# A change to a kernel

A Trainium2 kernel in raw Bass. Each change is traced through the code before it is run; then its result is given, and at the end why.

## The inputs

From the reference program:

~~~python
kernel_name = 'mk_xattn_ffn_d4_seqx_r8_81a8c9'
~~~

The reference program's inputs, by name, type and shape:

~~~text
x: float32 [8, 128, 512]
ctx_4096: float32 [8, 128, 512]
itok_BxS2_0_2047: int32 [8, 128]
mask_1x1xSxS2_ff0: float32 [1, 1, 128, 128]
L0_xattn_Wq: float32 [512, 512]
L0_xattn_Wk: float32 [512, 128]
L0_xattn_Wv: float32 [512, 128]
L0_xattn_Wo: float32 [512, 512]
L0_ffn_gate_t: int32 [1792, 512]
L0_ffn_up_t: int32 [1792, 512]
L0_ffn_down_t: int32 [512, 1792]
L0_ffn_gate_s: float32 [1792]
L0_ffn_up_s: float32 [1792]
L0_ffn_down_s: float32 [512]
L1_xattn_Wq: float32 [512, 4096]
L1_xattn_Wk: float32 [512, 1024]
L1_xattn_Wv: float32 [512, 1024]
L1_xattn_Wo: float32 [4096, 512]
L1_xattn_q_norm_w: float32 [128]
L1_xattn_k_norm_w: float32 [128]
L1_ffn_router_w: float32 [8, 512]
L1_ffn_router_b: float32 [8]
L1_ffn_A: float32 [8, 16, 512]
L1_ffn_Bm: float32 [8, 512, 16]
L2_xattn_Wq: float32 [512, 512]
L2_xattn_Wk: float32 [512, 128]
L2_xattn_Wv: float32 [512, 128]
L2_xattn_Wo: float32 [512, 512]
L2_ffn_W_gate: float32 [512, 8]
L2_ffn_b_gate: float32 [8]
L2_ffn_W_e: float32 [8, 512, 512]
L2_ffn_b_e: float32 [8, 512]
L3_xattn_q_proj_w: float32 [4096, 512]
L3_xattn_k_proj_w: float32 [1024, 512]
L3_xattn_v_proj_w: float32 [1024, 512]
L3_xattn_o_proj_w: float32 [512, 4096]
L3_xattn_q_norm_w: float32 [128]
L3_xattn_k_norm_w: float32 [128]
L3_ffn_base_w: float32 [512, 512]
L3_ffn_base_b: float32 [512]
L3_ffn_A: float32 [64, 512]
L3_ffn_B: float32 [16, 512, 64]
L3_ffn_router_w: float32 [16, 512]
~~~

## The kernel

This version passes the check below. Parts that the changes do not touch are left out, as marked.

~~~python
from contextlib import ExitStack
import numpy as np
import concourse.bass as bass
from concourse import mybir
F32 = mybir.dt.float32
F16 = mybir.dt.float16
BF16 = mybir.dt.bfloat16
I32 = mybir.dt.int32
U32 = mybir.dt.uint32
ALU = mybir.AluOpType
ACT = mybir.ActivationFunctionType
AXX = mybir.AxisListType.X
P = 128
B = 8
S = 128
T = B * S
# ... lines 17 to 19 left out
HPG = 4
# ... lines 21 to 24 left out
UNITS = B * G
# ... lines 26 to 41 left out
for _name, _n in (("ident", P), ("max_head", HPG), ("max_chunk", G), ("iota", 16), ("gate_s", FC), ("up_s", FC),
                  ("down_s", D), ("q1", 1), ("k1", 1), ("q3", 1), ("k3", 1), ("router1_b", 8),
                  ("router2_b", 8), ("base_b", D), ("mask", S)):
# ... lines 45 to 133 left out
TILES, LATE = (2, 1), (0, 1)
# ... lines 135 to 143 left out
def wide_loads(n, s):
    return [k for k in sorted(WIDE_LOADS[n]) if min(WIDE_LOADS[n][k], UNITS - 1) == s]
DOWN_LATE = [(FP - 1) * B - 2, (FP - 1) * B - 1, FP * B - 4, FP * B - 3, FP * B - 2, FP * B - 1]
DOWN_BANK = [0, 1, 2, 3, 1, 2]
def down_link(r):
    first = (FP - 1) * B
    return r if r < first - 2 or r >= first + 4 else r + 4 if r < first else r - 2
LN_GROUPS = [[(0, FIRST), (FIRST, B)], [(0, 4), (4, 6), (6, 7), (7, 8)], [(0, 4), (4, 8)]] + [[(0, FIRST), (FIRST, B)]] * 2 + \
            [[(0, 4), (4, 6), (6, 7), (7, 8)]] + [[(0, 2), (2, 4), (4, 6), (6, 8)]] + [[(0, FIRST), (FIRST, B)]]
def flow_link(n, g):
    return 0 if n == 2 else 1 + g
def ln_link(n, g):
    return sum(len(t) for t in LN_GROUPS[:n]) + g
def build(nc, ins, out):
    ctx = ExitStack()
    with ctx:
        def sb(name, shape, dt):
            return ctx.enter_context(nc.sbuf_tensor(name, [P] + shape, dt))
        def sem(name):
            return ctx.enter_context(nc.semaphore(name))
        x = sb("x", [B, D], F32)
        xn = sb("xn", [2, D], F32)
        xnT_hi, xnT_lo = sb("xnT_hi", [DC, T], F16), sb("xnT_lo", [DC, T], F16)
        ctxT_hi, ctxT_lo = sb("ctxT_hi", [DC, T], F16), sb("ctxT_lo", [DC, T], F16)
        const = sb("const", [NCONST], F32)
        expert_b = sb("expert_b", [8, D], F32)
        wgate2 = sb("wgate2", [DC * 8], F32)
        wgate2_hi, wgate2_lo = sb("wgate2_hi", [DC * 8], F16), sb("wgate2_lo", [DC * 8], F16)
        pos = sb("pos", [B], I32)
        raw = sb("raw", [2, QKV], F32)
        wa_hi, wa_lo = sb("wa_hi", [2, QKV], F16), sb("wa_lo", [2, QKV], F16)
        wo_hi, wo_lo = sb("wo_hi", [2, WOUT], F16), sb("wo_lo", [2, WOUT], F16)
        stats = sb("stats", [B, 6], F32)
        mv = sb("mv", [B, 2], F32)
        ln_log, ln_r0, ln_t, ln_r = (sb(n, [B], F32) for n in ("ln_log", "ln_r0", "ln_t", "ln_r"))
# ... lines 179 to 192 stand in the diff
        sq_hi, sq_lo = qT_hi[:, 0, :], qT_lo[:, 0, :]
        ones16 = sb("ones16", [1], F16)
        sumsq = sb("sumsq", [2], F32)
        rms_log, rms_r0, rms_t, rms_a = (sb(n, [6], F32) for n in ("rms_log", "rms_r0", "rms_t", "rms_a"))
        rms_r = sb("rms_r", [8, 6], F32)
        rawmax = sb("rawmax", [HPG], F32)
        total = sb("total", [2, HPG], F32)
        inv_total = sb("inv_total", [2, HPG], F32)
        w_comb = sb("w_comb", [2], F32)
        masked = sb("masked", [HPG * S], F32)
        bd_hi, bd_lo = sb("bd_hi", [2, 4 * HPG * S], F16), sb("bd_lo", [2, 4 * HPG * S], F16)
        qh_hi, qh_lo = bd_hi, bd_lo
        ctx_raw = [t[:, :, :].rearrange("p a b -> p (a b)").bitcast(F32) for t in (bd_hi, bd_lo)]
        rope_ab = sb("rope_ab", [2, D], F32)
        rope_a, rope_b = rope_ab[:, 0, :], rope_ab[:, 1, :]
        ropek_a, ropek_b = sb("ropek_a", [P], F32), sb("ropek_b", [P], F32)
        posf = sb("posf", [B], F32)
        angle, turns, red = (sb(n, [B, 2, 8], F32) for n in ("angle", "turns", "red"))
        trig = sb("trig", [B, 2, 8], F32)
        cosw, sinw = sb("cosw", [B, ND], F32), sb("sinw", [B, ND], F32)
        inv_total_n = sb("inv_total_n", [2, 16], F32)
        negmax_n = sb("negmax_n", [32], F32)
        hid = sb("hid", [2, D], F32)
        hid_flat = hid[:, :, :].rearrange("p a b -> p (a b)")
        ident_16, ident_b = sb("ident_16", [P], F16), sb("ident_b", [P], BF16)
        chunk_rows = sb("chunk_rows", [G, P], BF16)
        max_parts = sb("max_parts", [P], BF16)
        max_slots = max_parts[:, :].rearrange("p (m z h t) -> p z t m h", m=2, z=2, t=2)[:, 0]
        qst = bd_hi
        bd_flat = bd_lo[:, :, :].rearrange("p a b -> p (a b)")
        kst = bd_flat[:, 0:2048].rearrange("p (a c m t) -> p a c m t", a=2, c=4, m=2)
        max_rows = bd_flat[:, 2048:3072].bitcast(BF16).rearrange("p (a b) -> p a b", a=2)
        q_parts = hid_flat[:, :].bitcast(F16)
        p16 = hid_flat[:, :].bitcast(F16)
        def p_part(part, h, tiles):
            at = part * tiles * HPG * S
            return p16[:, at:at + tiles * HPG * S].rearrange("p (j h t) -> p j h t", j=tiles, h=HPG)[:, :, h, :]
        def p_turned_slot(s, tiles):
            return 0 if tiles == 2 else s % 2 * 2 * HPG * S
        def p_turned_part(s, part, j, tiles):
            at = p_turned_slot(s, tiles) + (part * tiles + j) * HPG * S
            return pT_flat[:, at:at + HPG * S]
        k_parts = squares[:, 0:256].bitcast(F16)
# ... lines 236 to 243 left out
        on = masked
# ... lines 245 to 270 left out
        def kv_bank(u):
            return bank[(KV, PT0)[u % 2]]
# ... lines 273 to 277 left out
            return bank[(Q, KV, S0)[b % 3] if n in (1, 5) and b < 6 else 4 + b % 4]
        def gate_unit(v):
            j, ch, hf = v // 4, v // 2 % 2, v % 2
            return (j, hf, ch) if j in (0, FP - 1) else (j, ch, hf)
        def down_bank(r):
            return bank[DOWN_BANK[DOWN_LATE.index(r)] if r in DOWN_LATE else 4 + r % 4]
        def s_bank(b, g):
            return bank[(S0, KV, PT0, PT1)[g % 4] if b == 0 else (S0, KV)[g % 2]]
        def o_bank(t):
            return bank[(S1, O, Y)[t % 3]]
        def halves16(q):
            return bank[q][:, :].bitcast(F16)
        def c(name):
            a, b = COLS[name]
            return const[:, a:b]
        ident = c("ident")
        def landed(k, p):
            src = raw[:, k % 2, 0:ITEMS[k][2]]
            if not ITEMS[k][5] and ITEMS[k][0] != "w_ffn0d":
                src = src.bitcast(I32)
            return src[:, piece_of(k, p)], WSCALE if ITEMS[k][5] else 1.0
        def split_to(k, p):
            hi, lo = (wa_hi, wa_lo) if ITEMS[k][3] == "qkv" else (wo_hi, wo_lo)
            return hi[:, ITEMS[k][4] % 2, piece_of(k, p)], lo[:, ITEMS[k][4] % 2, piece_of(k, p)]
        x_loaded = [sem(f"x_loaded{i}") for i in range(4)]
        const_loaded, expert_b_loaded, pos_loaded, wgate2_loaded = (
            sem(n) for n in ("const_loaded", "expert_b_loaded", "pos_loaded", "wgate2_loaded"))
        ctx_loaded = [sem(f"ctx_loaded{i}") for i in range(2)]
        raw_loaded = [sem(f"raw_loaded{i}") for i in range(2)]
        hi_split, split_done = sem("hi_split"), sem("split_done")
        ctx_hi_split, ctx_split, wgate2_split = sem("ctx_hi_split"), sem("ctx_split"), sem("wgate2_split")
        qkv_used, out_used = sem("qkv_used"), sem("out_used")
        w_comb_ready = sem("w_comb_ready")
        ln_stats = sem("ln_stats")
        ln_aggr, ln_est, ln_act, ln_newton, ln_shift, ln_norm, ln_T, ln_hi, ln_lo = (
            sem(n) for n in ("ln_aggr", "ln_est", "ln_act", "ln_newton", "ln_shift", "ln_norm", "ln_T", "ln_hi", "ln_lo"))
# ... lines 314 to 320 stand in the diff
            sem("w_" + n) for n in ("masked", "rowmax", "max", "inv", "meank", "meanq", "newton", "vlo", "plo",
                                    "qlo", "klo", "olo", "y"))
        (nb_projq, nb_proj, nb_turn_a, nb_turn_b, nb_turn_k, nb_maxT, nb_oT, nb_out) = (
            sem("nb_" + n) for n in ("projq", "proj", "turn_a", "turn_b", "turn_k", "maxT", "oT", "outp"))
        (ng_scores, ng_turned, ng_attn) = (sem("ng_" + n) for n in ("scores", "turned", "attn"))
        (nb_vhi, nb_qhi, nb_khi, nb_qst_a, nb_kst, nb_ohi, ng_exp) = (
            sem(n) for n in ("nb_vhi", "nb_qhi", "nb_khi", "nb_qst_a", "nb_kst", "nb_ohi", "ng_exp"))
        (nb_vlo, nb_rope_q, nb_rope_k, nb_qlo, nb_klo, nb_qst_b, nb_max_hi, nb_max_lo, nb_max_rows, nb_inv, nb_on, nb_olo,
         nb_y, ng_max) = (
            sem(n) for n in ("nb_vlo", "nb_rope_q", "nb_rope_k", "nb_qlo", "nb_klo", "nb_qst_b", "nb_max_hi", "nb_max_lo",
                             "nb_max_rows", "nb_inv", "nb_on", "nb_olo", "nb_y", "ng_max"))
        n_consts, nb_qn, nb_kn, nb_qparts, nb_kparts, ng_plo = (
            sem(n) for n in ("n_consts", "nb_qn", "nb_kn", "nb_qparts", "nb_kparts", "ng_plo"))
        angles, sines = sem("angles"), sem("sines")
        f0_gu, f0_y, f0_silu, f0_hid, f0_split, down_scaled, f0_add = (
            sem("f0_" + n) for n in ("gu", "y", "silu", "hid", "split", "down_scaled", "add"))
        f0_split_hi = sem("f0_split_hi")
        rt_z, rt_copy, rt_step, rt_exp, rt_done = (sem("rt_" + n) for n in ("z", "copy", "step", "exp", "done"))
        mx_mixed, mx_T, mx_hi, mx_lo, mx_y, mx_add, base_b_added = (
            sem("mx_" + n) for n in ("mixed", "T", "hi", "lo", "y", "add", "base_b_added"))
        e_y, e_tmp, e_relu, e_add = (sem("e_" + n) for n in ("y", "tmp", "relu", "add"))
        stored = sem("stored")
        block = ctx.enter_context(nc.Block())
        @block.sync
        def _(sp):
            sp.dma_start(pos[:, :], ins["pos"]).then_inc(pos_loaded, 16)
            for q in range(4):
                sp.dma_start(x[:, 2 * q:2 * q + 2, :], ins["x"][:, 2 * q:2 * q + 2, :]).then_inc(x_loaded[q], 16)
            sp.dma_start(raw[:, 0, :], ins["w_qkv0"][0]).then_inc(raw_loaded[0], 16)
            sp.dma_start(const[:, :], ins["const"]).then_inc(const_loaded, 16)
            def load(k, name, i):
                dst = raw[:, k % 2, 0:ITEMS[k][2]]
                if not ITEMS[k][5]:
                    dst = dst.bitcast(I32)
                sp.dma_start(dst, ins[name][i]).then_inc(raw_loaded[k % 2], 16)
            for h in range(2):
                sp.dma_start(ctx_raw[h], ins["ctxT"][h]).then_inc(ctx_loaded[h], 16)
            def load_item(k):
                name, i = ITEMS[k][0:2]
                if k >= 2:
                    sp.wait_ge(split_done, k - 1)
                load(k, name, i)
            def turn_probs(n, s):
                U = n * UNITS + s
                runs = HPG * TILES[n]
                if U:
                    sp.wait_ge(w_attn, U if n == 0 else max(U - 1, UNITS))
                at = p_turned_slot(s, TILES[n])
                sp.wait_ge(w_phi, U + 1)
                sp.dma_start_transpose(pT_flat[:, at:at + runs * S].rearrange("p (r t) -> p r t", r=runs),
                                       p16[:, 0:runs * S]).then_inc(w_turned_hi, 16)
                at += runs * S
                sp.wait_ge(w_plo, U + 1)
                sp.dma_start_transpose(pT_flat[:, at:at + runs * S].rearrange("p (r t) -> p r t", r=runs),
                                       p16[:, runs * S:2 * runs * S]).then_inc(w_turned, 16)
            for k in range(1, FIRST_LOAD[0]):
                load_item(k)
                if k == 2:
                    sp.dma_start(expert_b[:, :, :], ins["expert_b"]).then_inc(expert_b_loaded, 16)
                    sp.dma_start(wgate2[:, :], ins["wgate2"]).then_inc(wgate2_loaded, 16)
            def turn_keys(n, u):
                U = n * UNITS + u
# ... lines 383 to 398 stand in the diff
                    for k in range(FIRST_LOAD[0] + len(WIDE_LOADS[0]), FIRST_LOAD[1]):
                        load_item(k)
            sp.wait_ge(mx_add, 2 * B)
            sp.dma_start(out, x[:, :, :]).then_inc(stored, 16)
            sp.wait_ge(stored, 16)
        @block.gpsimd
        def _(pool):
            def ones(n):
                pool.memset(vn_hi[:, :, :, ND], 1.0)
                pool.memset(vn_lo[:, :, :, ND], 0.0)
                pool.memset(bd_flat[:, 0:2048], 0.0)
                pool.wait_ge(ln_T, (4 * n + 1) * B)
                for m in range(2):
                    pool.memset(k_part_slots[:, 3, m], 0.0)
                    op = pool.memset(q_part_slots[:, 3, m], 0.0)
                op.then_inc(n_consts, 1)
            def roped_q(b):
                pool.wait_ge(nb_rope_q, b + 1)
                if b:
                    pool.wait_ge(nb_qparts, b)
                pool.tensor_tensor(qn[:, :], rope_a, rope_b, ALU.add).then_inc(nb_qn, 1)
            def roped_k(b):
                pool.wait_ge(nb_rope_k, b + 1)
                if b:
                    pool.wait_ge(nb_kparts, b)
                pool.tensor_tensor(kn[:, 0:P], ropek_a[:, :], ropek_b[:, :], ALU.add).then_inc(nb_kn, 1)
            def q_lo(b):
                pool.wait_ge(nb_qhi, b + 1)
                pool.tensor_tensor(q_part_slots[:, 1], qn[:, :].rearrange("p (m c d) -> p m c d", m=2, d=ND),
                                   q_part_slots[:, 0], ALU.subtract).then_inc(nb_qparts, 1)
            def k_lo(b):
                pool.wait_ge(nb_khi, b + 1)
                pool.tensor_tensor(k_part_slots[:, 2], kn[:, 0:P].rearrange("p (m c d) -> p m c d", m=2, d=ND),
                                   k_part_slots[:, 0], ALU.subtract).then_inc(nb_kparts, 1)
            def max_lo(n, b):
                BB = n * B + b
                pool.wait_ge(nb_max_hi, BB + 1)
                pool.tensor_tensor(max_slots[:, 1], negmax_n[:, :].rearrange("p (m h) -> p m h", m=2), max_slots[:, 0],
                                   ALU.subtract).then_inc(nb_max_lo, 1)
            def probs_lo(n, j):
# ... lines 439 to 443 left out
                pool.tensor_tensor(lo, p32, hi, ALU.subtract).then_inc(ng_plo, 1)
# ... lines 445 to 470 left out
            for h in range(2):
                pool.wait_ge(ctx_hi_split, h + 1)
                pool.tensor_tensor(ctxT_lo[:, :, h * 512:(h + 1) * 512], ctx_raw[h].rearrange("p (c t) -> p c t", c=DC),
                                   ctxT_hi[:, :, h * 512:(h + 1) * 512], ALU.subtract).then_inc(ctx_split, 1)
# ... lines 475 to 481 left out
            pool.tensor_tensor(wgate2_lo[:, :], wgate2[:, :], wgate2_hi[:, :], ALU.subtract).then_inc(wgate2_split, 1)
# ... lines 483 to 489 left out
        def _(pe):
# ... lines 491 to 498 left out
            def tok(b):
                return slice(b * S, (b + 1) * S)
# ... lines 501 to 525 left out
            def narrow(n, name, filler):
# ... lines 527 to 531 left out
                def proj_q(b, half):
                    if half == 0:
# ... lines 534 to 536 left out
                    mm = passes(bank[Q][:, :], [(xnT_hi[:, k, tok(b)], xnT_lo[:, k, tok(b)], wqh[:, k, :], wql[:, k, :])
                                                for k in (2 * half, 2 * half + 1)], start=half == 0, stop=half == 1)
                    if half == 1:
# ... lines 540 to 551 left out
                def turn_q(b, half):
                    BB = n * B + b
                    if half == 0:
# ... lines 555 to 566 left out
                    for t in range(8):
                        at = (8 * half + t) * P
                        mm = pe.transpose(halves16((Q, KV)[half])[:, t * P:(t + 1) * P], q_parts[:, at:at + P], ident_16[:, :])
                    mm.then_inc((nb_turn_a, nb_turn_b)[half], 1)
# ... lines 571 to 609 left out
                def attend(j):
# ... lines 611 to 624 left out
                    for h in range(HPG):
                        at = (g % 4 * HPG + h) * (ND + 1)
                        mm = passes(o_bank(2 * b + g // 4)[:, at:at + ND + 1],
                                    [(hi[:, h * S:(h + 1) * S], lo[:, h * S:(h + 1) * S], vh, vl)])
# ... lines 629 to 634 left out
                def out_proj(b, half):
                    if half == 0:
# ... lines 637 to 641 left out
                    mm = passes(o_bank(2 * b + 1)[:, :], [(oT_hi[:, k * P:(k + 1) * P], oT_lo[:, k * P:(k + 1) * P],
                                                           wh[:, k, :], wl[:, k, :]) for k in (2 * half, 2 * half + 1)],
                                start=half == 0, stop=half == 1)
                    if half == 1:
                        mm.then_inc(nb_out, 1)
                    if half == 1 and b == B - 1:
# ... lines 648 to 745 left out
                    mm.then_inc(f0_y, 1)
                    if b == B - 1 and j < FP - 1:
                        pe.wait_ge(f0_y, down_link(r) + 1)
                        pe.sem_inc(out_used, 1)
                pe.wait_ge(ln_lo, B + 6)
                gate_up(1, (0,))
                pe.wait_ge(nb_y, B)
                turn_tile(1, 7)
                gate_up(1, (1,))
                for v in range(2, 4 * FP - 1):
                    if v == 2:
                        pe.wait_ge(ln_lo, 2 * B)
                    gate_up(v)
                    if v >= 4:
                        down_proj(v // 4 - 1, 2 * (v % 4))
                        down_proj(v // 4 - 1, 2 * (v % 4) + 1)
                    if v % 4 == 3:
                        pe.wait_ge(f0_gu, v + 1)
                        pe.sem_inc(qkv_used, 1)
                last = FP - 1
                for b in range(4):
                    down_proj(last, b)
                gate_up(4 * FP - 1)
                down_proj(last - 1, 6)
                down_proj(last - 1, 7)
                down_proj(last, 4)
                turn_tile(2, 0)
                turn_tile(2, 1)
                down_proj(last, 5)
                turn_tile(2, 2)
                turn_tile(2, 3)
                down_proj(last, 6)
                down_proj(last, 7)
                pe.wait_ge(f0_gu, 4 * FP)
                pe.sem_inc(qkv_used, 1)
            def wide(n, ln, name, tiles):
# ... lines 782 to 788 stand in the diff
                    for h in range(HPG):
# ... lines 790 to 796 stand in the diff
                    if s >= 0:
                        pe.wait_ge(w_vlo, U + 1)
                        pe.wait_ge(w_klo, U + 1)
                    wkh = wa_hi[:, sl, 2048:QKV].rearrange("p (c n) -> p c n", c=DC)
                    wkl = wa_lo[:, sl, 2048:QKV].rearrange("p (c n) -> p c n", c=DC)
                    for j in range(tiles):
                        sh, sl_ = (ctxT_hi, ctxT_lo) if j == 0 else (xnT_hi, xnT_lo)
                        mm = passes(kv_bank(s)[:, j * 256:(j + 1) * 256],
                                    [(sh[:, k, tok(b)], sl_[:, k, tok(b)], wkh[:, k, :], wkl[:, k, :]) for k in range(DC)])
                    mm.then_inc(w_kvproj, 1)
                def attend(U, s):
                    pe.wait_ge(w_vlo, U)
                    pe.wait_ge(w_turned_hi, 16 * U)
                    pe.wait_ge(w_turned, 16 * U)
                    if s >= 2:
                        pe.wait_ge(w_olo, U - 1)
                    v = (s - 1) % 4
                    mm = passes(bank[O][:, :], [(v_hi[:, v, j * P:(j + 1) * P], v_lo[:, v, j * P:(j + 1) * P],
                                                 p_turned_part(s - 1, 0, j, tiles), p_turned_part(s - 1, 1, j, tiles))
                                                for j in range(tiles)])
                    mm.then_inc(w_attn, 1)
                def project_q(U, s, parts=(0, 1)):
                    p = s + 5
                    half, h, sl = p // 4 % 2, p % 4, (par_a + p // B) % 2
                    if p % B == 0 and parts[0] == 0:
                        weights("w_qkv" + name, p // B)
                    if p == 1:
                        if n == 0:
                            pe.wait_ge(f0_add, FP * B)
                        else:
                            pe.wait_ge(e_tmp, 64)
                    if p == 4 and parts[0] == 0:
                        pe.wait_ge(ln_lo, (ln + 1) * B)
                    if p >= 5:
                        pe.wait_ge(w_qlo, U + 5)
                    elif p >= 2 and parts[0] == 0:
                        pe.wait_ge(w_qlo, U + 4)
                    where = slice(half * 512, (half + 1) * 512)
# ... lines 835 to 849 left out
                def out_proj(U, s, half):
# ... lines 851 to 853 left out
                    if half == 0:
# ... lines 855 to 861 left out
                    mm = passes(y_bank(n, s - 1)[:, :], [(oT_hi[:, h * S:(h + 1) * S], oT_lo[:, h * S:(h + 1) * S],
                                                 wh[:, h, :], wl[:, h, :]) for h in (range(0, early), range(early, HPG))[half]],
                                start=half == 0, stop=half == 1)
                    if half == 1:
# ... lines 866 to 1063 left out
        def _(act):
            def high(k, p):
# ... lines 1066 to 1074 left out
                act.activation(split_to(k, p)[0], src, ACT.Copy, scale=scale).then_inc(hi_split, 1)
# ... lines 1076 to 1081 left out
            def tile_high(n, b):
                act.wait_ge(ln_T, n * B + b + 1)
                act.activation(xnT_hi[:, :, b * S:(b + 1) * S],
                               ln_bank(n, b)[:, :].rearrange("p (c t) -> p c t", c=DC), ACT.Copy).then_inc(ln_hi, 1)
# ... lines 1086 to 1099 left out
            def ctx_high(h):
                act.wait_ge(ctx_loaded[h], 16)
                act.activation(ctxT_hi[:, :, h * 512:(h + 1) * 512], ctx_raw[h].rearrange("p (c t) -> p c t", c=DC),
                               ACT.Copy).then_inc(ctx_hi_split, 1)
            def narrow(n, rope):
                def q_part(b):
# ... lines 1106 to 1114 left out
                    for slot in (0, 2):
                        op = act.activation(q_part_slots[:, slot], src.rearrange("p (m c d) -> p m c d", m=2, d=ND), ACT.Copy,
                                            scale=scale)
                    op.then_inc(nb_qhi, 1)
                def k_part(b):
# ... lines 1120 to 1127 left out
                    for slot in (0, 1):
                        op = act.activation(k_part_slots[:, slot], src.rearrange("p (m c d) -> p m c d", m=2, d=ND), ACT.Copy,
                                            scale=scale)
                    op.then_inc(nb_khi, 1)
                def v_part(b):
# ... lines 1133 to 1138 left out
                    act.activation(vn_hi[:, b % 4, :, 0:ND], bank[KV][:, P:2 * P].rearrange("p (g d) -> p g d", d=ND), ACT.Copy,
                                   scale=UNSCALE).then_inc(nb_vhi, 1)
                def q_rows(b):
# ... lines 1142 to 1145 left out
                    act.activation(qst[:, b % 2, 0:1024], halves16(Q)[:, :], ACT.Copy).then_inc(nb_qst_a, 1)
                def max_hi(b):
# ... lines 1148 to 1152 left out
                    act.activation(max_slots[:, 0], src, ACT.Copy).then_inc(nb_max_hi, 1)
# ... lines 1154 to 1162 left out
                def out_hi(b):
# ... lines 1164 to 1166 left out
                    act.activation(oT_hi[:, :], o_bank(2 * b + 1)[:, :], ACT.Copy).then_inc(nb_ohi, 1)
# ... lines 1168 to 1207 left out
                j, ch, hf = gate_unit(v)
                act.wait_ge(f0_gu, v + 1)
                if v >= 2:
                    act.wait_ge(f0_hid, v - 1)
                cc = 2 * j + ch
                act.activation(silu[:, v % 2, :], bank[2 * (v % 2)][:, :], ACT.Silu,
                               scale=c("gate_s")[:, cc:cc + 1]).then_inc(f0_silu, 1)
            def ffn0():
                for v in range(4 * FP):
                    if v:
                        gate(v)
                    for k, p in ffn0_pieces(v):
                        high(k, p)
                act.preload_act_table_set(LOG_EXP)
                inverse_roots(2, 0)
                for b in range(4):
                    tile_high(2, b)
            def wide(n, tiles):
                width = tiles * S
                nr = 4 + tiles
                def queries(p):
                    act.wait_ge(w_qproj, n * UNITS + p + 1)
                    if p:
                        act.wait_ge(w_sums, n * UNITS + p)
                    act.activation(squares[:, 0:512], q_bank(p)[:, :], ACT.Square, scale=UNSCALE)
                    act.activation(sq_hi, q_bank(p)[:, :], ACT.Square, scale=UNSCALE).then_inc(w_sqq, 1)
                    act.activation(qh_hi[:, p // 4 % 2, p % 4 * 512:(p % 4 + 1) * 512], q_bank(p)[:, :], ACT.Copy,
                                   scale=w_comb[:, n:n + 1]).then_inc(w_qhi, 1)
                def root(chain, lo, hi):
                    act.activation(rms_log[:, lo:hi], rms_a[:, lo:hi], ACT.Ln).then_inc(w_log, 1)
                    act.wait_ge(w_log, n * CHAINS + chain)
                    act.activation(rms_r0[:, lo:hi], rms_log[:, lo:hi], ACT.Exp, scale=-0.5).then_inc(w_rms0, 1)
                def query_root(p, chain):
                    act.wait_ge(w_meanq, n * UNITS + p + 1)
                    root(chain, 0, 4)
# ... lines 1243 to 1252 stand in the diff
                    for j in range(tiles):
                        act.activation(squares[:, (4 + j) * P:(5 + j) * P], kv_bank(u)[:, 2 * j * P:(2 * j + 1) * P],
                                       ACT.Square, accum_out=sumsq[:, j:j + 1])
                    kv = kv_bank(u)[:, 0:tiles * 256].rearrange("p (j s) -> p j s", j=tiles)
                    act.activation(v_hi[:, u % 4, 0:width].rearrange("p (j s) -> p j s", j=tiles), kv[:, :, P:2 * P],
                                   ACT.Copy, scale=UNSCALE).then_inc(w_vhi, 1)
                def prologue():
                    U = n * UNITS
                    queries(0)
                    if n == 0:
                        inverse_roots(2, 1)
                        flow_norm(2, 1)
                    else:
                        flow_norm(6, 3)
                    queries(1)
                    query_root(0, 1)
                    for b in range(4 if n == 0 else 6, B):
                        tile_high(4 * n + 2, b)
                    queries(2)
                    query_root(1, 2)
                    act.wait_ge(w_kvproj, U + 1)
                    if n:
                        act.wait_ge(w_meank, U)
                    keys_of(0)
                    act.wait_ge(w_meank, U + 1)
                    root(3, 4, nr)
                    queries(3)
                    keys_hi(0, n * CHAINS + 3)
                    query_root(2, 4)
                    act.wait_ge(w_kvproj, U + 2)
                    keys_of(1)
                    act.wait_ge(w_meank, U + 2)
                    root(5, 4, nr)
                    queries(4)
                    query_root(3, 6)
# ... lines 1288 to 1290 left out
                def step(s):
# ... lines 1292 to 1295 left out
                    def soft():
                        if s < UNITS:
# ... lines 1298 to 1300 left out
                            for h in range(HPG):
                                bk, at = divmod(h * width, 512)
                                if tiles == 2:
                                    src, scale = bank[S0 + bk][:, at:at + width], rms_r[:, ring + h, s % 4:s % 4 + 1]
                                else:
                                    src, scale = masked[:, h * S:(h + 1) * S], 1.0
                                op = act.activation(probs[:, par, h * width:(h + 1) * width], src, ACT.Exp,
# ... lines 1308 to 1326 left out
                    def out_hi():
                        if 1 <= s - LATE[n] <= UNITS:
# ... lines 1329 to 1331 left out
                            act.activation(oT_hi[:, :], bank[O][:, :], ACT.Copy).then_inc(w_ohi, 1)
                    def probs_hi():
                        if s < UNITS:
                            act.wait_ge(w_inv, U + 1)
                            if U:
                                act.wait_ge(w_turned_hi, 16 * U)
                            for h in range(HPG):
                                pr = probs[:, par, h * width:(h + 1) * width].rearrange("p (j t) -> p j t", j=tiles)
                                op = act.activation(p_part(0, h, tiles), pr, ACT.Copy, scale=inv_total[:, par, h:h + 1])
# ... lines 1341 to 1368 left out
            def router(n, E, low, soft):
                if n == 2:
                    for q in range(2):
                        act.wait_ge(rt_done, B + q + 2)
                        act.activation(down[:, 4 * q:4 * q + 4, 0:low], quad(q)[:, :, E:E + low], ACT.Copy,
                                       scale=0.5 * UNSCALE).then_inc(rt_copy, 1)
                elif low:
                    for b in range(B):
                        act.wait_ge(rt_done, n * B + b + 1)
                        act.activation(down[:, b, 0:low], bank[b][:, E:E + low], ACT.Copy, scale=0.5 * UNSCALE).then_inc(rt_copy, 1)
# ... lines 1379 to 1381 left out
            def mix(n, chunks):
                for b in range(B):
# ... lines 1384 to 1386 left out
                    for k in range(0, chunks, 4):
                        w = min(4, chunks - k) * P
                        src = bank[b % 2 if n == 0 else k // 4]
                        op = act.activation(mixT(n, b)[0][:, k * P:k * P + w], src[:, 0:w], ACT.Copy)
# ... lines 1391 to 1442 left out
        def _(dve):
            def low(k, p):
# ... lines 1445 to 1447 left out
                op = dve.scalar_tensor_tensor(lo, src, scale, hi, ALU.mult, ALU.subtract)
# ... lines 1449 to 1484 left out
            def norm_tile(n, b):
                if b >= 4:
                    dve.wait_ge(ln_T, n * B + b - 3)
                if n in (3, 7) and b == 2:
                    dve.wait_ge(w_turned_hi, 16 * (n // 4 + 1) * UNITS)
                    dve.wait_ge(w_turned, 16 * (n // 4 + 1) * UNITS)
                slot = (flow_slot if n == 2 else xn_slot)[b % 4]
                dve.tensor_scalar(slot, x[:, b, :], mv[:, b, 0:1], ln_r[:, b:b + 1], ALU.subtract,
# ... lines 1493 to 1497 left out
            def low_part(n, b):
                dve.wait_ge(ln_hi, n * B + b + 1)
                dve.tensor_tensor(xnT_lo[:, :, b * S:(b + 1) * S], ln_bank(n, b)[:, :].rearrange("p (c t) -> p c t", c=DC),
                                  xnT_hi[:, :, b * S:(b + 1) * S], ALU.subtract).then_inc(ln_lo, 1)
# ... lines 1502 to 1545 left out
            def narrow(n, rope):
                def heads(ap, h):
                    return ap.rearrange("p (h d) -> p h d", h=h)
                def q_part(b):
# ... lines 1550 to 1556 left out
                    else:
# ... lines 1558 to 1560 left out
                        for m in range(2):
                            op = dve.scalar_tensor_tensor(q_part_slots[:, 1, m], heads(bank[Q][:, m * 256:(m + 1) * 256], 16),
                                                          0.25 * UNSCALE, q_part_slots[:, 0, m], ALU.mult, ALU.subtract)
# ... lines 1564 to 1569 left out
                def kv_part(b):
# ... lines 1571 to 1580 left out
                    dve.scalar_tensor_tensor(vn_lo[:, b % 4, :, 0:ND], heads(bank[KV][:, P:2 * P], G), UNSCALE,
                                             vn_hi[:, b % 4, :, 0:ND], ALU.mult, ALU.subtract).then_inc(nb_vlo, 1)
                    if not rope:
                        if b:
                            dve.wait_ge(nb_turn_k, BB)
                        for m in range(2):
                            op = dve.scalar_tensor_tensor(k_part_slots[:, 2, m], heads(bank[KV][:, m * 64:(m + 1) * 64], 4), UNSCALE,
                                                          k_part_slots[:, 0, m], ALU.mult, ALU.subtract)
# ... lines 1589 to 1605 left out
                def k_rows(b):
# ... lines 1607 to 1612 left out
                    for m in range(2):
                        half = slice(m * 64, (m + 1) * 64)
                        op = dve.tensor_copy(kst[half, b % 2, :, m, :], halves16(Q)[half, 0:512].rearrange("p (c t) -> p c t", c=4))
# ... lines 1616 to 1624 left out
                def normalise(b, half):
                    BB = n * B + b
                    t = 2 * BB + half
                    dve.wait_ge(ng_attn, BB * G + 4 * half + 4)
                    o = o_bank(2 * b + half)[:, 0:16 * (ND + 1)].rearrange("p (h d) -> p h d", h=16)
                    dve.reciprocal(inv_total_n[:, half, :], o[:, :, ND]).then_inc(nb_inv, 1)
# ... lines 1631 to 1633 left out
                    dve.tensor_tensor(heads(on[:, half * 256:(half + 1) * 256], 16), o[:, :, 0:ND],
                                      inv_total_n[:, half, :].unsqueeze(2).broadcast_to([P, 16, ND]), ALU.mult).then_inc(nb_on, 1)
                def out_lo(b):
                    dve.wait_ge(nb_ohi, n * B + b + 1)
                    dve.tensor_tensor(oT_lo[:, :], o_bank(2 * b + 1)[:, :], oT_hi[:, :], ALU.subtract).then_inc(nb_olo, 1)
# ... lines 1639 to 1704 left out
            def hidden(v):
# ... lines 1706 to 1720 left out
                dve.tensor_tensor(hid_lo[:, j % 2, ch, where], hid[:, v % 2, :], hid_hi[:, j % 2, ch, where],
                                  ALU.subtract).then_inc(f0_split, 1)
# ... lines 1723 to 1753 left out
                hidden(4 * FP - 1)
                roots(2, 0)
                for b in range(4):
                    norm_tile(2, b)
                add((FP - 1) * B - 2)
                add((FP - 1) * B - 1)
                low_part(2, 0)
                finish(4)
                for b in range(1, 4):
                    low_part(2, b)
                for b in range(5, B):
                    finish(b)
                variances(2, 1)
            def wide(n, tiles, eps):
                width = tiles * S
                nr = 4 + tiles
                def refine(s, chain, lo, hi):
                    dve.wait_ge(w_rms0, chain)
                    newton(rms_a[:, lo:hi], rms_r0[:, lo:hi], rms_t[:, lo:hi], rms_r[:, s % 8, lo:hi], w_newton,
                           (chain - 1) * 3)
                    dve.wait_ge(w_newton, chain * 3)
                def values_low(s):
                    kv = kv_bank(s)[:, 0:tiles * 256].rearrange("p (j s) -> p j s", j=tiles)
                    v = (s + 2) % 4
                    dve.scalar_tensor_tensor(v_lo[:, v, 0:width].rearrange("p (j s) -> p j s", j=tiles),
                                             kv[:, :, P:2 * P], UNSCALE,
                                             v_hi[:, v, 0:width].rearrange("p (j s) -> p j s", j=tiles),
                                             ALU.mult, ALU.subtract).then_inc(w_vlo, 1)
                def queries(p):
                    dve.wait_ge(w_sqq, n * UNITS + p + 1)
                    dve.tensor_tensor(sq_lo, squares[:, 0:512], sq_hi, ALU.subtract).then_inc(w_sqlo, 1)
                    dve.wait_ge(w_qhi, n * UNITS + p + 1)
                    piece = slice(p % 4 * 512, (p % 4 + 1) * 512)
                    dve.scalar_tensor_tensor(qh_lo[:, p // 4 % 2, piece], q_bank(p)[:, :], w_comb[:, n:n + 1],
                                             qh_hi[:, p // 4 % 2, piece], ALU.mult, ALU.subtract).then_inc(w_qlo, 1)
# ... lines 1789 to 1797 stand in the diff
                    dve.tensor_scalar(rms_a[:, 0:4], sum_bank(p)[:, 256:260], WSCALE * WSCALE / P, eps * WSCALE * WSCALE,
                                      ALU.mult, ALU.add).then_inc(w_meanq, 1)
                def mean_keys(s):
                    dve.wait_ge(w_vhi, n * UNITS + s + 3)
                    dve.tensor_scalar(rms_a[:, 4:nr], sumsq[:, 0:tiles], 1.0 / P, eps * WSCALE * WSCALE, ALU.mult,
                                      ALU.add).then_inc(w_meank, 1)
                def prologue():
                    first = n * CHAINS
                    queries(0)
                    if n == 0:
                        flow_roots(2, 1)
                    mean_q(0)
                    queries(1)
                    refine(-4, first + 1, 0, 4)
                    for b in range(4 if n == 0 else 6, B):
                        low_part(4 * n + 2, b)
                    mean_q(1)
                    queries(2)
                    refine(-3, first + 2, 0, 4)
                    mean_keys(-2)
                    values_low(-2)
                    refine(-2, first + 3, 4, nr)
                    mean_q(2)
                    queries(3)
                    keys_low(-2)
                    refine(-2, first + 4, 0, 4)
                    mean_keys(-1)
                    values_low(-1)
                    refine(-1, first + 5, 4, nr)
                    mean_q(3)
                    queries(4)
                    refine(-1, first + 6, 0, 4)
                    keys_low(-1)
                    if n == 0:
                        for k, p in wide_pieces(n, -1):
                            low(k, p)
                def step(s):
# ... lines 1835 to 1838 left out
                    def maxima():
                        if s < UNITS:
                            root = rms_r[:, ring:ring + 4, s % 4]
                            dve.wait_ge(w_scores, U + 1)
# ... lines 1843 to 1852 left out
                            else:
                                for h in range(HPG):
                                    op = dve.scalar_tensor_tensor(masked[:, h * S:(h + 1) * S], bank[S0][:, h * S:(h + 1) * S],
# ... lines 1856 to 1874 left out
                    def out_lo():
                        if 1 <= s - LATE[n] <= UNITS:
                            dve.wait_ge(w_ohi, U - LATE[n])
                            dve.tensor_tensor(oT_lo[:, :], bank[O][:, :], oT_hi[:, :], ALU.subtract).then_inc(w_olo, 1)
                    def probs_lo():
                        if s < UNITS:
                            dve.wait_ge(w_phi, U + 1)
                            if U:
                                dve.wait_ge(w_turned, 16 * U)
                            for h in range(HPG):
                                pr = probs[:, par, h * width:(h + 1) * width].rearrange("p (j t) -> p j t", j=tiles)
                                op = dve.scalar_tensor_tensor(p_part(1, h, tiles), pr, inv_total[:, par, h:h + 1],
                                                              p_part(0, h, tiles), ALU.mult, ALU.subtract)
# ... lines 1888 to 1943 left out
            def router(n, E, bias, low, soft, eps):
# ... lines 1945 to 1964 left out
                if soft:
                    route_link(dve.tensor_reduce(rmax[:, :], lg, AXX, ALU.max))
                    route_link(dve.tensor_tensor(rprob[:, :, 0:E], lg, rmax[:, :].unsqueeze(2).broadcast_to([P, B, E]),
                                                 ALU.subtract))
# ... lines 1969 to 1997 left out
            def mix(n, E, R, scale):
# ... lines 1999 to 2011 left out
                def mixed_low(b):
                    dve.wait_ge(mx_hi, n * B + b + 1)
                    hi, lo = mixT(n, b)
                    for k in range(0, chunks, 4):
                        w = min(4, chunks - k) * P
                        src = bank[b % 2 if n == 0 else k // 4]
                        op = dve.tensor_tensor(lo[:, k * P:k * P + w], src[:, 0:w], hi[:, k * P:k * P + w], ALU.subtract)
# ... lines 2019 to 2189 left out
~~~

## The check

Each version is built for the chip and then run in the instruction-level simulator with its race detector on. The run must end, and the outputs must be finite and agree with the reference within bounds. A version can fail by a data race, a semaphore race, a deadlock, NaN or inf, wrong values, a read of memory that it has not written, or a refusal by the build. The simulator fills memory that was never written with NaN and refuses most reads of bytes that still belong to an earlier tile. The race detector takes semaphore waits and drains, with what follows from them, as order. Queue order serves between TensorE's matmuls and transposes, except in the row-tile case below; on another engine it does not order a compute instruction's write after an earlier compute instruction's read, whatever the distance. It also counts as data races, when nothing orders them, two engines on one PSUM bank and 32-partition quadrant, reads included; two matmuls from different row tiles of one tiling mode into one bank and quadrant; and two Pool instructions in which different Q7 cores both read or both write the same 16 partitions, the cores being counted from each operand's start partition. A wait on an engine's compute instruction covers its earlier compute instructions. Most reads of SBUF or PSUM bytes last written under another tensor's name are refused, padding included.

## Change 1, to the kernel above

~~~diff
--- before.py
+++ after.py
@@ -179,14 +179,14 @@
         ln_a, ln_b = sb("ln_a", [B], F32), sb("ln_b", [B], F32)
         qn = sb("qn", [D], F32)
         kn = sb("kn", [P], F32)
-        k16 = sb("k16", [4 * P], F16)
+        k16 = sb("k16", [2, 4 * P], F16)
         probs = sb("probs", [2, HPG * 2 * S], F32)
         pT = sb("pT", [2, 2, HPG * S], F16)
         pT_hi, pT_lo = pT[:, 0], pT[:, 1]
         pT_flat = pT[:, :, :, :].rearrange("p a j r -> p (a j r)")
         v_hi, v_lo = sb("v_hi", [4, 2 * P], F16), sb("v_lo", [4, 2 * P], F16)
         qT_hi, qT_lo = sb("qT_hi", [2, HPG * S], F16), sb("qT_lo", [2, HPG * S], F16)
-        kT = sb("kT", [4 * S], F16)
+        kT = sb("kT", [2, 4 * S], F16)
         oT_hi, oT_lo = sb("oT_hi", [HPG * S], F16), sb("oT_lo", [HPG * S], F16)
         negmax = sb("negmax", [2, HPG], F32)
         squares = sb("squares", [6 * P], F32)
@@ -314,7 +314,8 @@
         (w_kvproj, w_qproj, w_sums, w_scores, w_attn, w_out) = (
             sem("w_" + n) for n in ("kvproj", "qproj", "sums", "scores", "attn", "outp"))
         w_sqlo = sem("w_sqlo")
-        w_turned_hi, w_turned, w_kturned = sem("w_turned_hi"), sem("w_turned"), sem("w_kturned")
+        w_turned_hi, w_turned = sem("w_turned_hi"), sem("w_turned")
+        w_kturned = [sem(f"w_kturned{i}") for i in range(2)]
         (w_exp, w_sqq, w_log, w_rms0, w_vhi, w_phi, w_qhi, w_khi, w_ohi) = (
             sem("w_" + n) for n in ("exp", "sqq", "log", "rms0", "vhi", "phi", "qhi", "khi", "ohi"))
         (w_masked, w_rowmax, w_max, w_inv, w_meank, w_meanq, w_newton, w_vlo, w_plo, w_qlo, w_klo, w_olo, w_y) = (
@@ -383,16 +384,17 @@
                 runs = 2 * TILES[n]
                 sp.wait_ge(w_khi, U + 1)
                 sp.wait_ge(w_klo, U + 1)
-                if U:
-                    sp.wait_ge(w_scores, U)
-                sp.dma_start_transpose(kT[:, 0:runs * S].rearrange("p (r t) -> p r t", r=runs),
-                                       k16[:, 0:runs * P]).then_inc(w_kturned, 16)
+                if U >= 2:
+                    sp.wait_ge(w_scores, U - 1)
+                sp.dma_start_transpose(kT[:, u % 2, 0:runs * S].rearrange("p (r t) -> p r t", r=runs),
+                                       k16[:, u % 2, 0:runs * P]).then_inc(w_kturned[u % 2], 16)
             for n in range(2):
                 turn_keys(n, 0)
+                turn_keys(n, 1)
                 for s in range(UNITS):
-                    if s < UNITS - 1:
-                        turn_keys(n, s + 1)
                     turn_probs(n, s)
+                    if s < UNITS - 2:
+                        turn_keys(n, s + 2)
                     for k in wide_loads(n, s):
                         load_item(k)
                 if n == 0:
@@ -782,7 +784,7 @@
                 par_a, par_o = ITEMS[NUMBER["w_qkv" + name, 0]][4] % 2, ITEMS[NUMBER["w_out" + name, 0]][4] % 2
                 width = tiles * S
                 def scores(U, s):
-                    pe.wait_ge(w_kturned, 16 * (U + 1))
+                    pe.wait_ge(w_kturned[s % 2], 16 * (U // 2 + 1))
                     if s >= 1:
                         pe.wait_ge(w_exp, U)
                     half, b = s // 4 % 2, s % 4
@@ -790,7 +792,7 @@
                         bk, at = divmod(h * width, 512)
                         q = slice(h * 512 + b * S, h * 512 + (b + 1) * S)
                         mm = passes(bank[S0 + bk][:, at:at + width],
-                                    [(qh_hi[:, half, q], qh_lo[:, half, q], kT[:, 0:width], kT[:, width:2 * width])])
+                                    [(qh_hi[:, half, q], qh_lo[:, half, q], kT[:, s % 2, 0:width], kT[:, s % 2, width:2 * width])])
                     mm.then_inc(w_scores, 1)
                 def project_kv(U, s):
                     b, sl = (s + 2) % B, (par_a + (s + 2) // B) % 2
@@ -1243,10 +1245,10 @@
                 def keys_hi(u, chain):
                     act.wait_ge(w_vlo, n * UNITS + u + 1)
                     act.wait_ge(w_newton, 3 * chain)
-                    if n or u:
-                        act.wait_ge(w_kturned, 16 * (n * UNITS + u))
+                    if n or u >= 2:
+                        act.wait_ge(w_kturned[u % 2], 16 * ((n * UNITS + u) // 2))
                     for j in range(tiles):
-                        op = act.activation(k16[:, j * P:(j + 1) * P], kv_bank(u)[:, 2 * j * P:(2 * j + 1) * P], ACT.Copy,
+                        op = act.activation(k16[:, u % 2, j * P:(j + 1) * P], kv_bank(u)[:, 2 * j * P:(2 * j + 1) * P], ACT.Copy,
                                             scale=rms_r[:, (u - 2) % 8, 4 + j:5 + j])
                     op.then_inc(w_khi, 1)
                 def keys_of(u):
@@ -1789,9 +1791,9 @@
                 def keys_low(s):
                     dve.wait_ge(w_khi, n * UNITS + s + 3)
                     for j in range(tiles):
-                        op = dve.scalar_tensor_tensor(k16[:, (tiles + j) * P:(tiles + j + 1) * P],
+                        op = dve.scalar_tensor_tensor(k16[:, s % 2, (tiles + j) * P:(tiles + j + 1) * P],
                                                       kv_bank(s)[:, 2 * j * P:(2 * j + 1) * P], rms_r[:, s % 8, 4 + j:5 + j],
-                                                      k16[:, j * P:(j + 1) * P], ALU.mult, ALU.subtract)
+                                                      k16[:, s % 2, j * P:(j + 1) * P], ALU.mult, ALU.subtract)
                     op.then_inc(w_klo, 1)
                 def mean_q(p):
                     dve.wait_ge(w_sums, n * UNITS + p + 1)
~~~

### Trace

1. The diff, in order.
 - `k16` goes from [512] to [2, 512] F16 and `kT` likewise: 1 KiB more per partition each.
 - `w_kturned` becomes a list of two semaphores.
 - `turn_keys`: a slot `u % 2` on both buffers, the wait on `w_scores` moved back by one, the increment on `w_kturned[u % 2]`.
 - SP loop: `turn_keys(n, 1)` hoisted, `turn_keys(n, s + 2)` placed after `turn_probs(n, s)` and before the wide loads.
 - PE `scores`: per-slot wait and per-slot `kT` operands.
 - ACT `keys_hi`: per-slot wait and per-slot write of `k16`.
 - DVE `keys_low`: per-slot read and write of `k16`.

2. Space and semaphores. Growth is 2048 bytes per partition. The total cannot be formed, since `NCONST` and several allocations are left out. The printed `sem(...)` calls give about 127 names, one more now, against the 256 that the Trainium skill gives per NeuronCore. Nothing printed closes the space question either way, but the growth is small.

3. Are slot, counts and parity consistent? `UNITS = B * G` with B = 8 is even, so U % 2 = u % 2 in both phases. `keys_low(s)` takes s = unit - 2. In the prologue -2 % 2 = 0 and -1 % 2 = 1 in Python, matching units 0 and 1. Later, s and s + 2 have the same parity. `keys_hi(u)` uses `u % 2`, `turn_keys` uses `u % 2`, and `scores(U, s)` uses `s % 2`, where s is the unit scored (the old wait `16 * (U + 1)` names it). All four agree.

4. Values on the semaphores. Turns of U = 0, 2, 4 raise `w_kturned[0]` to 16, 32, 48. `scores` for U = 0 waits 16 * (0 // 2 + 1) = 16, for U = 1 waits 16 on the other, for U = 2 waits 32, for U = 5 waits 48. For n = 1, s = 0 the wait is 16 * (UNITS/2 + 1), the first turn of the second phase on that slot. Each wait names its own turn.
 `keys_hi(u)` waits for 16 * ((n*UNITS + u) // 2): for u = 2 that is 16, turn 0; for u = 3 it is 16 on the odd one, turn 1; for n = 1, u = 0 it is 16 * UNITS/2, every even turn of phase 0. For n = 0, u = 0 and 1 the wait is skipped, and those slots have had no reader. The counts close.

5. `k16` reuse. ACT writes the high half of slot u % 2 for unit u. Earlier accesses are ACT's own write of the high half for unit u - 2, the DMA read of turn u - 2, and DVE's read of the high half and write of the low half for unit u - 2. The DMA issued after `sp.wait_ge(w_klo, U + 1)`, so its completion, which ACT awaits, follows DVE's work too. DVE's own write of the low half for unit u follows `dve.wait_ge(w_khi, ...)`, hence ACT's wait, hence the DMA's end. No access is loose.

6. `kT` reuse. Turn U writes the slot that `scores` of U - 2 read. `if U >= 2: sp.wait_ge(w_scores, U - 1)` means U - 1 score groups done, units 0 to U - 2. For U = 2 it is 1, unit 0 finished. For U = UNITS, the first of phase 1, it is UNITS - 1, so units up to UNITS - 2 are done, which is the last even unit. U = 0 and 1 have no earlier reader. This closes.

7. Semaphore race: can increments of two turns mix? The Trainium skill's DMA page warns that two DMAs in flight on one semaphore let a wait pass early. With one semaphore, turns U and U + 1 could now be in flight together; the split puts them on different ones. Turn U + 2 shares with U, but it issues only after `w_scores` reaches U + 1, that is after PE's `scores` of U, which waited for turn U's full 16. So at most one turn is in flight per semaphore.
 Several transposes may now overlap, keys with keys or with probabilities. The DMA page names corruption for transposes on different descriptor streams; all printed ones are issued from SP, one stream.

8. SP order and deadlock. Before: K0, K1, P0, L0, K2, P1, L1, K3, ... After: K0, K1, P0, K2, L0, P1, K3, L1, ... The order among K and P is unchanged; only each L(s) moves behind K(s+2).
 K1 at the head: needs `w_khi` and `w_klo` of unit 1. DVE's prologue holds `keys_low(-1)`, which waits for ACT's `keys_hi(1)`, expected among the left-out prologue lines. `keys_hi(1)` no longer waits for turn 0. This was already ahead of P0.
 K(s+2) needs `w_scores` at s + 1, already met once P(s) has had probabilities of unit s, and keys of unit s + 2. `keys_hi(s + 2)` waits for turn s, finished before scores of s. No cycle among K, P, scores and attend.
 Last trips: s = UNITS - 3 issues K(UNITS - 1), then `if s < UNITS - 2` is false. With K0 and K1 every unit is turned once.

9. Can L(s) behind K(s+2) close a cycle? It would need the keys of unit s + 2, made in step s, to sit behind a split of an item that L(s) itself loads. `project_kv` takes its weight set by `(s + 2) // B`, so the load would have to be consumed in the same step that issues it. `WIDE_LOADS`, `wide_pieces` and the order of ACT's and DVE's steps are left out. What shows is that L(s) was already issued after P(s), so behind step s's exponentials and low parts; a piece consumed in that same step would have stalled on a full weight transfer. The clamp `min(..., UNITS - 1)` only touches trips with no K behind P. This remains a possibility without evidence.

10. Lost transitive order. The old wait in `keys_hi(u)` covered turn u - 1 and so scores of u - 2. Which access leaned on that? PE writes `kv_bank(s)` only after `w_vlo` and `w_klo` at U + 1, unchanged. `rms_r` rows come round after eight units, and DVE waits for later ACT results (`w_rms0`) before writing; a wait on an engine's compute instruction covers its earlier compute instructions. The score banks are guarded by `pe.wait_ge(w_exp, U)`. `hid`, shared with `p16`, is guarded in `norm_tile` by `w_turned_hi` and `w_turned`, unchanged. No printed access relied on the wider wait.

11. Operands and unwritten bytes. n = 0: tiles 2, runs 4, DMA reads columns 0 to 511 of a slot; ACT writes 0 to 255, DVE 256 to 511. n = 1: tiles 1, runs 2, columns 0 to 127 by ACT and 128 to 255 by DVE, 0 to 255 read. PE reads `kT` 0 to width and width to 2*width, exactly the turned range. The slot stride is 1024 bytes, keeping the 32-byte alignment the DMA page asks of a transpose; dtype is 2-byte and 128 partitions are used. The indexed slice has the same shape that `rearrange("p (r t) -> p r t")` took before. Every byte read has its writer under its own name.

12. Weighing. The riskiest new access is turn U overwriting a `kT` slot while scores lag by only one unit; `sp.wait_ge(w_scores, U - 1)` closes it, and the two semaphores close the overlap of two turns. The remaining doubts are the load order in step 9 and the unsummed space in step 2, neither with a printed line against it. The forecast is that the version passes.

Verdict before the run: it passes the check (chance of passing: 85 in 100).

### Result

The version passed the check.

## Why change 1 passed

A near version failed with a semaphore race:

~~~text
SemaphoreRace: SP (I-103) increments semaphore 139:w_kturned from 16 to 32 and is not ordered after PE (I-5158)'s wait for it >= 16, which can be met by SP (I-100) (incremented it to 16) and also by this update: on hardware the wait may pass after either.
~~~

From that version to this one:

~~~diff
--- before.py
+++ after.py
@@ -315,5 +315,6 @@
             sem("w_" + n) for n in ("kvproj", "qproj", "sums", "scores", "attn", "outp"))
         w_sqlo = sem("w_sqlo")
-        w_turned_hi, w_turned, w_kturned = sem("w_turned_hi"), sem("w_turned"), sem("w_kturned")
+        w_turned_hi, w_turned = sem("w_turned_hi"), sem("w_turned")
+        w_kturned = [sem(f"w_kturned{i}") for i in range(2)]
         (w_exp, w_sqq, w_log, w_rms0, w_vhi, w_phi, w_qhi, w_khi, w_ohi) = (
             sem("w_" + n) for n in ("exp", "sqq", "log", "rms0", "vhi", "phi", "qhi", "khi", "ohi"))
@@ -387,5 +388,5 @@
                     sp.wait_ge(w_scores, U - 1)
                 sp.dma_start_transpose(kT[:, u % 2, 0:runs * S].rearrange("p (r t) -> p r t", r=runs),
-                                       k16[:, u % 2, 0:runs * P]).then_inc(w_kturned, 16)
+                                       k16[:, u % 2, 0:runs * P]).then_inc(w_kturned[u % 2], 16)
             for n in range(2):
                 turn_keys(n, 0)
@@ -784,5 +785,5 @@
                 width = tiles * S
                 def scores(U, s):
-                    pe.wait_ge(w_kturned, 16 * (U + 1))
+                    pe.wait_ge(w_kturned[s % 2], 16 * (U // 2 + 1))
                     if s >= 1:
                         pe.wait_ge(w_exp, U)
@@ -1246,5 +1247,5 @@
                     act.wait_ge(w_newton, 3 * chain)
                     if n or u >= 2:
-                        act.wait_ge(w_kturned, 16 * (n * UNITS + u - 1))
+                        act.wait_ge(w_kturned[u % 2], 16 * ((n * UNITS + u) // 2))
                     for j in range(tiles):
                         op = act.activation(k16[:, u % 2, j * P:(j + 1) * P], kv_bank(u)[:, 2 * j * P:(2 * j + 1) * P], ACT.Copy,
~~~

Two key slots let SP issue the turn of U = 1 before PE has scored U = 0, because `if U >= 2:` leaves that turn without a wait on `w_scores`. That is where the change could most easily break.

The near version kept one `w_kturned`. Its message names the pair: SP (I-103) takes it from 16 to 32, not ordered after PE (I-5158)'s wait for 16, which SP (I-100) was meant to meet. By the differing lines these are the turns of U = 1 and U = 0, and the wait in `scores` for U = 0.

Here `.then_inc(w_kturned[u % 2], 16)` puts neighbouring turns on different semaphores, and `pe.wait_ge(w_kturned[s % 2], 16 * (U // 2 + 1))` counts only its own. Turn U + 2 shares turn U's semaphore, but `sp.wait_ge(w_scores, U - 1)` then asks for U + 1, after PE's wait for turn U. ACT's wait in `keys_hi` precedes the `w_khi` that turn U + 2 needs.

The kernel before had one semaphore but waited `w_scores` at U, so turn 1 followed PE's wait.

The rule behind the message: an increment that a wait did not count must be ordered after the wait or after the increments that the wait counted. The Trainium skill's DMA page gives the chip's reason: engines finish separately, so two DMAs in flight on one semaphore can fill its count early.

The trace in hindsight. Step 7 decided it: one turn in flight per semaphore, held by `w_scores`. It names PE's wait only; ACT's wait on the same semaphore is ordered too, through `w_khi`.

The recount gives 127 semaphore names before and 128 after, 2048 bytes of growth, and the same order K0, K1, P0, K2, P1, K3.

Step 8 took the place of `keys_hi(1)` from left-out lines, step 9 the load schedule, step 10 the aliasing of the norm slots. The pass settles the space doubt of step 2 and the deadlock doubt of step 9 for this build and simulator; a run on the chip is not run.

To carry over. When a DMA buffer gets a second slot and the wait that held back the next DMA is loosened, check for each completion semaphore that the next increment is ordered after every wait on an earlier value, or after the increments that such a wait counted. If two DMAs can be in flight, give each slot its own semaphore, as the DMA page advises.
